# Cross-attention output evacuation: the high part read straight from PSUM on the Scalar engine, the raw copy moved to the Vector engine

A Trainium2 kernel in raw Bass, reviewed for correctness before it was run.

## The reference

~~~python
import numpy as np
import jax
import jax.numpy as jnp
def _softmax(x, axis=-1):
    return jax.nn.softmax(x, axis=axis)
def _gelu(x):
    return jax.nn.gelu(x, approximate=True)
def _silu(x):
    return jax.nn.silu(x)
def _sigmoid(x):
    return jax.nn.sigmoid(x)
def _layernorm(x, axis=-1, eps=1e-05):
    m = jnp.mean(x, axis=axis, keepdims=True)
    v = jnp.var(x, axis=axis, keepdims=True)
    return (x - m) / jnp.sqrt(v + eps)
def _scatter_add(tgt, idx, src, axis=0):
    return tgt.at[idx].add(src)
def _segment_sum(src, seg, n):
    return jax.ops.segment_sum(src, seg, n)
kernel_name = 'mk_decoder_preln_d1_seqx_r4_f8b758'
def setup_inputs(seed: int=0):
    np.random.seed(seed)
    _w = jnp.asarray
    def _rec_inputs():
        import jax
        import jax.numpy as jnp
        _rk = jax.random.key(seed)
        x = -0.0002928 + 1 * jax.random.normal(jax.random.fold_in(_rk, 1), (16, 128, 256), jnp.float32)
        _lenS = 128 - jax.random.randint(jax.random.fold_in(_rk, 7), (16,), 0, max(1, 128 // 4) + 1, jnp.int32)
        _lenS2 = 128 - jax.random.randint(jax.random.fold_in(_rk, 8), (16,), 0, max(1, 128 // 4) + 1, jnp.int32)
        _ctx_512P = jax.random.normal(jax.random.fold_in(_rk, 11), (16, 16, 128), jnp.float32)
        _ctx_512c = jax.random.dirichlet(jax.random.fold_in(_rk, 511), 0.3 * jnp.ones((16,), jnp.float32), (16, 128))
        _ctx_512t = jnp.einsum('bsk,bkd->bsd', _ctx_512c, _ctx_512P)
        _ctx_512t = _ctx_512t * jax.lax.rsqrt(jnp.mean(jnp.square(_ctx_512t)) + 1e-12) * 0.953939
        ctx_512 = -1.52775e-05 + 0.999936 * (_ctx_512t + 0.3 * jax.random.normal(jax.random.fold_in(_rk, 611), (16, 128, 128), jnp.float32))
        return (x, ctx_512)
    x, ctx_512 = _rec_inputs()
    def _L0_attn_setup():
        import jax, jax.numpy as jnp
        import numpy as np
        CLIP_VAL = 8
        FRACTION_BITS = 12
        SCALE = float(2 ** FRACTION_BITS)
        EPS = 1.0 / SCALE
        HEADS = 16
        DIM_HEAD = 64
        def make_fxp(x):
            c = CLIP_VAL - EPS
            x = jnp.clip(x, -c, c)
            return jnp.trunc(x * SCALE) / SCALE
        key = jax.random.key(seed)
        k1, k2, k3, k4 = jax.random.split(key, 4)
        B, N, D = (4, 512, 256)
        inner = HEADS * DIM_HEAD
        x = jax.random.normal(k1, (B, N, D), dtype=jnp.float32)
        w_qkv = jax.random.normal(k2, (3 * inner, D), dtype=jnp.float32) * D ** (-0.5)
        w_proj = jax.random.normal(k3, (D, inner), dtype=jnp.float32) * inner ** (-0.5)
        b_proj = jax.random.normal(k4, (D,), dtype=jnp.float32) * 0.01
        return {'x': x, 'w_qkv': w_qkv, 'w_proj': w_proj, 'b_proj': b_proj}
    _L0_attn_all = _L0_attn_setup()
    _L0_attn_in = {k: v for k, v in _L0_attn_all.items() if k in ('w_qkv', 'w_proj', 'b_proj')}
    del _L0_attn_all
    def _L0_xattn_setup():
        import jax, jax.numpy as jnp
        import numpy as np
        NUM_HEADS = 16
        HEAD_DIM = 64
        Q_DIM = 256
        KV_DIM = 128
        INNER = NUM_HEADS * HEAD_DIM
        key = jax.random.key(seed)
        ks = jax.random.split(key, 7)
        B, N, M = (32, 128, 512)
        q = jax.random.normal(ks[0], (B, N, Q_DIM), dtype=jnp.float32)
        kv = jax.random.normal(ks[1], (B, M, KV_DIM), dtype=jnp.float32)
        Wq = jax.random.normal(ks[2], (Q_DIM, INNER), dtype=jnp.float32) / np.sqrt(Q_DIM)
        Wk = jax.random.normal(ks[3], (KV_DIM, INNER), dtype=jnp.float32) / np.sqrt(KV_DIM)
        Wv = jax.random.normal(ks[4], (KV_DIM, INNER), dtype=jnp.float32) / np.sqrt(KV_DIM)
        Wo = jax.random.normal(ks[5], (INNER, Q_DIM), dtype=jnp.float32) / np.sqrt(INNER)
        bo = jax.random.normal(ks[6], (Q_DIM,), dtype=jnp.float32) * 0.01
        return {'q': q, 'kv': kv, 'Wq': Wq, 'Wk': Wk, 'Wv': Wv, 'Wo': Wo, 'bo': bo}
    _L0_xattn_all = _L0_xattn_setup()
    _L0_xattn_in = {k: v for k, v in _L0_xattn_all.items() if k in ('Wq', 'Wk', 'Wv', 'Wo', 'bo')}
    del _L0_xattn_all
    def _L0_ffn_setup():
        import jax, jax.numpy as jnp
        import numpy as np
        D_MODEL, D_FF, NUM_EXPERTS, RANK, TOP_K = (256, 1024, 8, 16, 2)
        B, S = (8, 512)
        def _expert_ffn(h, wi_w, wo_w, A, Bm):
            inter = jnp.einsum('bsd,fd->bsf', h, wi_w)
            lora = jnp.einsum('bsr,fr->bsf', jnp.einsum('bsd,rd->bsr', h, A), Bm)
            inter = jax.nn.relu(inter + lora)
            return jnp.einsum('bsf,df->bsd', inter, wo_w)
        key = jax.random.key(seed)
        ks = jax.random.split(key, 8)
        hidden_states = jax.random.normal(ks[0], (B, S, D_MODEL), dtype=jnp.float32)
        wi_w = jax.random.normal(ks[1], (D_FF, D_MODEL), dtype=jnp.float32) * (1.0 / np.sqrt(D_MODEL))
        wo_w = jax.random.normal(ks[2], (D_MODEL, D_FF), dtype=jnp.float32) * (1.0 / np.sqrt(D_FF))
        lora_As = jax.random.uniform(ks[3], (NUM_EXPERTS, RANK, D_MODEL), dtype=jnp.float32, minval=-1.0, maxval=1.0) / np.sqrt(D_MODEL)
        lora_Bs = jax.random.normal(ks[4], (NUM_EXPERTS, D_FF, RANK), dtype=jnp.float32) * 0.02
        top_k_indices = jnp.arange(TOP_K, dtype=jnp.int32)
        top_k_values = jax.random.uniform(ks[5], (TOP_K,), dtype=jnp.float32)
        return {'hidden_states': hidden_states, 'wi_w': wi_w, 'wo_w': wo_w, 'lora_As': lora_As, 'lora_Bs': lora_Bs, 'top_k_indices': top_k_indices, 'top_k_values': top_k_values}
    _L0_ffn_all = _L0_ffn_setup()
    _L0_ffn_in = {k: v for k, v in _L0_ffn_all.items() if k in ('wi_w', 'wo_w', 'lora_As', 'lora_Bs', 'top_k_indices', 'top_k_values')}
    del _L0_ffn_all
    return {'x': x, 'ctx_512': ctx_512, 'L0_attn_w_qkv': _L0_attn_in['w_qkv'], 'L0_attn_w_proj': _L0_attn_in['w_proj'], 'L0_attn_b_proj': _L0_attn_in['b_proj'], 'L0_xattn_Wq': _L0_xattn_in['Wq'], 'L0_xattn_Wk': _L0_xattn_in['Wk'], 'L0_xattn_Wv': _L0_xattn_in['Wv'], 'L0_xattn_Wo': _L0_xattn_in['Wo'], 'L0_xattn_bo': _L0_xattn_in['bo'], 'L0_ffn_wi_w': _L0_ffn_in['wi_w'], 'L0_ffn_wo_w': _L0_ffn_in['wo_w'], 'L0_ffn_lora_As': _L0_ffn_in['lora_As'], 'L0_ffn_lora_Bs': _L0_ffn_in['lora_Bs'], 'L0_ffn_top_k_indices': _L0_ffn_in['top_k_indices'], 'L0_ffn_top_k_values': _L0_ffn_in['top_k_values']}
def reference(x, ctx_512, L0_attn_w_qkv, L0_attn_w_proj, L0_attn_b_proj, L0_xattn_Wq, L0_xattn_Wk, L0_xattn_Wv, L0_xattn_Wo, L0_xattn_bo, L0_ffn_wi_w, L0_ffn_wo_w, L0_ffn_lora_As, L0_ffn_lora_Bs, L0_ffn_top_k_indices, L0_ffn_top_k_values):
    import jax
    import jax.numpy as jnp
    def _L0_attn_ref(x, w_qkv, w_proj, b_proj):
        import jax, jax.numpy as jnp
        import numpy as np
        CLIP_VAL = 8
        FRACTION_BITS = 12
        SCALE = float(2 ** FRACTION_BITS)
        EPS = 1.0 / SCALE
        HEADS = 16
        DIM_HEAD = 64
        def make_fxp(x):
            c = CLIP_VAL - EPS
            x = jnp.clip(x, -c, c)
            return jnp.trunc(x * SCALE) / SCALE
        B, N, D = x.shape
        h, d = (HEADS, DIM_HEAD)
        scale = d ** (-0.5)
        qkv = jnp.einsum('bnd,ed->bne', x, w_qkv)
        q, k, v = jnp.split(qkv, 3, axis=-1)
        tohd = lambda t: t.reshape(B, N, h, d).transpose(0, 2, 1, 3)
        q, k, v = (make_fxp(tohd(q)), make_fxp(tohd(k)), make_fxp(tohd(v)))
        dots = make_fxp(jnp.einsum('bhnd,bhmd->bhnm', q, k) * scale)
        attn = make_fxp(jax.nn.softmax(dots, axis=-1))
        attn = make_fxp(attn)
        out = make_fxp(jnp.einsum('bhnm,bhmd->bhnd', attn, v))
        out = out.transpose(0, 2, 1, 3).reshape(B, N, h * d)
        out = make_fxp(jnp.einsum('bne,de->bnd', out, w_proj) + b_proj)
        out = make_fxp(out)
        return out
    def _L0_xattn_ref(q, kv, Wq, Wk, Wv, Wo, bo):
        import jax, jax.numpy as jnp
        import numpy as np
        NUM_HEADS = 16
        HEAD_DIM = 64
        Q_DIM = 256
        KV_DIM = 128
        INNER = NUM_HEADS * HEAD_DIM
        B, N, _ = q.shape
        M = kv.shape[1]
        scale = HEAD_DIM ** (-0.5)
        qh = (q @ Wq).reshape(B, N, NUM_HEADS, HEAD_DIM).transpose(0, 2, 1, 3)
        kh = (kv @ Wk).reshape(B, M, NUM_HEADS, HEAD_DIM).transpose(0, 2, 1, 3)
        vh = (kv @ Wv).reshape(B, M, NUM_HEADS, HEAD_DIM).transpose(0, 2, 1, 3)
        scores = jnp.einsum('bhnd,bhmd->bhnm', qh, kh) * scale
        attn = jax.nn.softmax(scores, axis=-1)
        out = jnp.einsum('bhnm,bhmd->bhnd', attn, vh)
        out = out.transpose(0, 2, 1, 3).reshape(B, N, INNER)
        return out @ Wo + bo
    def _L0_ffn_ref(hidden_states, wi_w, wo_w, lora_As, lora_Bs, top_k_indices, top_k_values):
        import jax, jax.numpy as jnp
        import numpy as np
        D_MODEL, D_FF, NUM_EXPERTS, RANK, TOP_K = (256, 1024, 8, 16, 2)
        B, S = (8, 512)
        def _expert_ffn(h, wi_w, wo_w, A, Bm):
            inter = jnp.einsum('bsd,fd->bsf', h, wi_w)
            lora = jnp.einsum('bsr,fr->bsf', jnp.einsum('bsd,rd->bsr', h, A), Bm)
            inter = jax.nn.relu(inter + lora)
            return jnp.einsum('bsf,df->bsd', inter, wo_w)
        out = jnp.zeros_like(hidden_states)
        for k in range(top_k_values.shape[0]):
            A = jnp.take(lora_As, top_k_indices[k], axis=0)
            Bm = jnp.take(lora_Bs, top_k_indices[k], axis=0)
            out = out + top_k_values[k] * _expert_ffn(hidden_states, wi_w, wo_w, A, Bm)
        return out
    x = x + _L0_attn_ref(_layernorm(x, axis=-1), L0_attn_w_qkv, L0_attn_w_proj, L0_attn_b_proj)
    x = x + _L0_xattn_ref(_layernorm(x, axis=-1), ctx_512, L0_xattn_Wq, L0_xattn_Wk, L0_xattn_Wv, L0_xattn_Wo, L0_xattn_bo)
    x = x + _L0_ffn_ref(_layernorm(x, axis=-1), L0_ffn_wi_w, L0_ffn_wo_w, L0_ffn_lora_As, L0_ffn_lora_Bs, L0_ffn_top_k_indices, L0_ffn_top_k_values)
    return x
_drawn_inputs = setup_inputs
def setup_inputs(seed=0):
    import zlib
    import numpy as np
    out = dict(_drawn_inputs(seed))
    spreads = {}
    factors = {'L0_attn_b_proj': 7.223,
     'L0_xattn_bo': 6.913,
     'L0_ffn_lora_As': 2.825,
     'L0_ffn_lora_Bs': 2.81,
     'L0_ffn_top_k_values': 8.0}
    for name, (base, spread) in spreads.items():
        noise = np.random.default_rng([zlib.crc32(name.encode()), seed]).standard_normal(out[name].shape)
        drawn = base * np.exp(spread * noise) if base else spread * noise
        out[name] = jnp.asarray(drawn.astype(out[name].dtype))
    for name, factor in factors.items():
        out[name] = (out[name] * factor).astype(out[name].dtype)
    return out
~~~

## The kernel before

This version passed the check below.

Parts that the change does not touch are left out, as marked.

~~~python
import numpy as np
import concourse.bass as bass
from concourse import mybir
from concourse.alu_op_type import AluOpType as ALU
F32 = mybir.dt.float32
F32R = mybir.dt.float32r
BF16 = mybir.dt.bfloat16
I16 = mybir.dt.int16
I32 = mybir.dt.int32
ACT = mybir.ActivationFunctionType
AX = mybir.AxisListType.X
P = 128
B, NT, D = 16, 128, 256
H, DH = 16, 64
E = H * DH
F = 1024
CTX = 128
RANK = 16
GB = 4
G = B // GB
TOK = GB * NT
KD = D // P
NP = H // 2
NF = F // P
NQ = 4
STEP = 256
QW = E // NQ
FIX = 4096.0
GROW = 1.0 + 2.0 ** -22
LOW = -(8.0 * FIX - 1.0)
EPS = 1e-5
# ... lines 32 to 41 left out
BLOCKS = 3 * NP
LAG = 3
def build(nc, x, ctxT, wqk, wv, wp, b_proj, wB, bo, wiT, wdT, lora_A, lora_AT, lora_BT, top_i, top_v, out):
# ... lines 45 to 74 left out
    la0, _, nxt = place("la0", [96, D], F32R, at=nxt)
    o_raw, _, nxt = place("o_raw", [P, TOK], F32, at=nxt)
    assert nxt <= s_at
    o_sgn = sb("o_sgn", [P, TOK], BF16)
    aT_sb = sb("aT_sb", [P, 8, NT], F32)
    oT_hi = sb("oT_hi", [P, TOK], F32R)
    oT_lo = sb("oT_lo", [P, TOK], F32R)
    sgn = sb("sgn", [P, 2, TOK], BF16)
# ... lines 83 to 127 left out
    assert nxt <= region_b + 4 * 4 * E
    tile_hi, tile_lo = (oT2_hi, oT_hi), (oT2_lo, oT_lo)
    assert mem["at"] <= nc.sbuf_usable_end, mem["at"] - nc.sbuf_usable_end
    banks = [nc.alloc_psum_tensor(f"bank{i}", [P, 512], F32) for i in range(6)]
    pair = nc.alloc_psum_tensor("pair", [P, 1024], F32)
    banks += [pair[:, 0:512], pair[:, 512:1024]]
    o_pair = pair[:, :].rearrange("p (a f) -> p a f", a=2)[:, :, 0:TOK // 2]
    y_ps = banks[0:2]
    proj_ps = banks[2:4]
# ... lines 137 to 146 left out
    def sem(name):
        return nc.alloc_semaphore(name)
# ... lines 149 to 163 left out
    b_S, b_mx, b_e, b_rs, b_p, b_T = (sem(n) for n in ("b_S", "b_mx", "b_e", "b_rs", "b_p", "b_T"))
    b_pT, b_av, b_ohi, b_olo, b_pj = (sem(n) for n in ("b_pT", "b_av", "b_ohi", "b_olo", "b_pj"))
    b_half, b_raw = sem("b_half"), sem("b_raw")
    b_z, b_xb, b_x = sem("b_z"), sem("b_xb"), sem("b_x")
    g_la, g_la0, g_lb, cw_done = sem("g_la"), sem("g_la0"), sem("g_lb"), sem("cw_done")
# ... lines 169 to 187 left out
    LOW_ORDER = (("qk", 1), ("qk", 2), ("v", 1), ("qk", 3), ("qk", 4), ("v", 2), ("p", 0), ("qk", 5), ("p", 1),
# ... lines 189 to 205 left out
    with nc.Block() as block:
# ... lines 207 to 501 left out
        def _(pe):
# ... lines 503 to 562 left out
            def project_out(n, p, ready, done, weights, y_free, batches=range(GB)):
# ... lines 564 to 566 left out
                for b in batches:
                    first = p == 0 and b % 2 == 0
                    last = split3(y_ps[b // 2][:, (b % 2) * D:(b % 2 + 1) * D],
                                  [t[:, b * P:(b + 1) * P] for t in (oT_hi, oT_lo)],
                                  [w[:, p, :] for w in weights], first, p == NP - 1, skip_group_check=True)
                if GB - 1 in batches:
                    last.then_inc(done, 1)
            def a_scores(n, s, blk):
                wait(pe, a_fx, blk)
                wait(pe, a_si, 2 * n)
                for b in range(GB):
                    for hh in range(2):
                        last = pe.matmul(s_ps[hh][:, b * P:(b + 1) * P],
                                         q_sb[hh * DH:(hh + 1) * DH, s % 2, b * P:(b + 1) * P],
                                         k_sb[hh * DH:(hh + 1) * DH, s % 2, b * P:(b + 1) * P],
                                         start=True, stop=True)
                        if b == GB - 1:
                            last.then_inc(a_S, 1)
            def a_slot(g, s, first=False):
                n = NP * g + s
                lagged = not (first and s < LAG)
                if first and s == LAG:
                    pe.wait_ge(idb, 1)
                if lagged:
                    a_transpose(n - LAG, (s - LAG) % 2)
                def block(t, i):
                    if first and t > 0 and i == 0:
                        wait(pe, w_lo, low_count("qk", t))
                    a_block(g, 3 * t + i, [w[:, t, :, i, :] for w in (wqk_hi, wqk_lo)])
                if not (first and 0 < s <= LAG):
                    block(s, 0)
                block(s, 1)
                def project(batches=range(GB)):
                    if not (first and s <= LAG):
                        p = (s - LAG - 1) % NP
                        if first:
                            wait(pe, w_lo, low_count("p", p // 2))
                        project_out(n - LAG - 1, p, a_olo, a_pj, (wp_hi, wp_lo), (a_z, 2 * g), batches)
                project(range(GB) if s < NP - 1 else (0, 1, 2))
                if first and s == 0:
                    wait(pe, w0_lo, 2)
                elif first and s % 2 == 0:
                    wait(pe, w_lo, low_count("v", s // 2))
                a_rows(g, s)
                if s == NP - 1:
                    project((3,))
                if lagged:
                    p = (s - LAG) % NP
                    gg = g if s >= LAG else g - 1
                    a_attend(n - LAG, p, BLOCKS * gg + 6 * (p // 2) + 6)
                if s == NP - 1:
                    normed_T(g + 1, lambda: wait(pe, a_ri, BLOCKS * (g + 1)))
                if first and s < LAG:
                    block(s + 1, 0)
                a_scores(n, s, BLOCKS * g + 3 * s + 2)
            for b in range(GB):
                wait(pe, *((ln_xn, 1) if b == GB - 1 else (ln_x0, b + 1)))
                for kt in range(KD):
                    last = pe.transpose(proj_ps[kt][:, b * P:(b + 1) * P], xn[:, b, kt * P:(kt + 1) * P], ident[:, :])
                    if b == GB - 1:
                        last.then_inc(ln_T, 1)
            keep_busy(5)
            pe.wait_ge(w0_lo, 1)
            for s in range(NP):
                a_slot(0, s, first=True)
            with pe.Fori(1, G) as g:
                for s in range(NP):
                    a_slot(g, s)
            pe.wait_ge(wB_done, 6)
            def b_block(g, s, what):
                n = NP * g + s
                if what == "q":
                    out_ = first_qk_ps if opens_b(g, s) else q_ps
                    wait(pe, ln_lo, 2 * (G + g) + 2)
                    if opens_b(g, s):
                        wait(pe, b_k, n)
                    else:
                        wait(pe, b_raw, n - LAG)
                        if n == LAG:
                            pe.wait_ge(a_oi, NP * G)
                    for kt in range(KD):
                        last = split3(out_[:, :], [w[kt][:, s * P:(s + 1) * P] for w in (wq_hi, wq_lo)],
                                      [t[:, kt, :] for t in (xnT_hi, xnT_lo)], kt == 0, kt == KD - 1)
                elif what == "k":
                    out_ = first_qk_ps if opens_b(g, s) else k_ps
                    if opens_b(g, s):
                        wait(pe, b_q, n + 1)
                    elif n == LAG:
                        pe.wait_ge(a_aT, NP * G)
                    if s == 0:
                        wait(pe, b_clo, g + 1)
                    last = split3(out_[:, :], [w[:, s * P:(s + 1) * P] for w in (wk_hi, wk_lo)],
                                  [t[:, :] for t in (cT_hi, cT_lo)], True, True)
                else:
                    out_ = first_v_ps if opens_b(g, s) else v_ps
                    wait(pe, b_pT0, n - LAG + 1)
                    if s == 0:
                        wait(pe, b_clo, g + 1)
                    col = QW * (s // 2)
                    for i in range(2):
                        b = 2 * (s % 2) + i
                        last = split3(out_[:, i * QW:(i + 1) * QW], [t[:, b * P:(b + 1) * P] for t in (cT_hi, cT_lo)],
                                      [w[:, col:col + QW] for w in (wvB_hi, wvB_lo)], i == 0, True,
                                      skip_group_check=True)
                last.then_inc(b_blk, 1)
            def b_transpose(g, s, drain, merging):
                n = NP * g + s - LAG
                half = n % 2
                wait(pe, b_p, n + 1)
                if s > 0 and not drain:
                    wait(pe, b_v, NP * g + s)
                if n == 0:
                    pe.wait_ge(b_k, LAG)
                for hh in range(2):
                    out_ = (drain_pT_ps if drain else pT_ps)[hh]
                    if s == 0:
                        wait(pe, ln_lo, 2 * (G + g) + (2 if drain else hh + 1))
                    if hh == 0:
                        wait(pe, b_pT0, n)
                    else:
                        wait(pe, b_pT, n)
                        if drain and s == 0:
                            wait(pe, b_raw, n)
                        if merging and s > 3:
                            pe.wait_ge(m_sum, s - 3)
                    for b in range(GB):
                        last = pe.transpose(out_[:, b * P:(b + 1) * P], p_f[:, half, GB * hh + b, :], ident[:, :])
                last.then_inc(b_T, 1)
            def b_attend_quarters(n, p, v_count, step):
                if step == 0:
                    wait(pe, b_pT, n + 1)
                    wait(pe, b_v, v_count)
                    wait(pe, b_q, n + LAG + 1)
                    wait(pe, b_k, n + LAG + 1)
                else:
                    wait(pe, b_half, n + 1)
                for b in range(2):
                    for keys in range(2):
                        side = keys ^ step
                        for hh in range(2):
                            h0 = (2 * p + hh) * DH
                            at = slice(keys * DH, (keys + 1) * DH)
                            last = pe.matmul(o_pair[hh * DH:(hh + 1) * DH, side, b * P:(b + 1) * P],
                                             v_sb[at, 2 * side + b, h0:h0 + DH], aT_sb[at, GB * hh + 2 * side + b, :],
                                             start=step == 0 and b == 0, stop=step == 1, skip_group_check=True)
                last.then_inc((b_half, b_av)[step], 1)
            def b_scores_quarters(n, s):
                wait(pe, b_q, n + 1)
                wait(pe, b_k, n + 1)
                wait(pe, b_e, n)
                for b in range(GB):
                    for rows in range(2):
                        for hh in range(2):
                            at = b * P + rows * DH
                            last = pe.matmul(s_ps[hh][rows * DH:(rows + 1) * DH, b * P:(b + 1) * P],
                                             q_sb[hh * DH:(hh + 1) * DH, s % 2, at:at + DH],
                                             k_sb[hh * DH:(hh + 1) * DH, s % 2, b * P:(b + 1) * P],
                                             start=True, stop=True)
                            if b == GB - 1 and rows == 1:
                                last.then_inc(b_S, 1)
            def b_attend(n, p, v_count):
                wait(pe, b_pT, n + 1)
                wait(pe, b_v, v_count)
                wait(pe, b_raw, NP * G - LAG)
                wait(pe, b_olo, n)
                for b in range(GB):
                    for hh in range(2):
                        h0 = (2 * p + hh) * DH
                        last = pe.matmul(o_ps[hh * DH:(hh + 1) * DH, b * P:(b + 1) * P], v_sb[:, b, h0:h0 + DH],
                                         aT_sb[:, GB * hh + b, :], start=True, stop=True)
                last.then_inc(b_av, 1)
            def b_scores(g, n, s):
                wait(pe, b_q, n + 1)
                wait(pe, b_k, n + 1)
                if isinstance(n, int) and n == 0:
                    wait(pe, a_si, 2 * NP * G)
                wait(pe, b_e, n)
                for b in range(GB):
                    for hh in range(2):
                        last = pe.matmul(s_ps[hh][:, b * P:(b + 1) * P],
                                         q_sb[hh * DH:(hh + 1) * DH, s % 2, b * P:(b + 1) * P],
                                         k_sb[hh * DH:(hh + 1) * DH, s % 2, b * P:(b + 1) * P],
                                         start=True, stop=True)
                        if b == GB - 1:
                            last.then_inc(b_S, 1)
            def b_merge(c):
                if c == 0:
                    pe.wait_ge(g_la0, 3)
                    pe.wait_ge(g_lb, 4)
                kt, half = c // 2, c % 2
                pe.matmul(pT_ps[1][:, :], la0[:, kt * P:(kt + 1) * P], lb1T[:, half * TOK:(half + 1) * TOK],
                          start=True, stop=True).then_inc(m_mm, 1)
            def b_slot(g, s, first=False, drain=False, merging=False):
                n = NP * g + s
                lagged = not (first and s < LAG) and not (drain and s >= LAG)
                def transposes():
                    if opens_b(g, s):
                        a_transpose(NP * G + s - LAG, (s - LAG) % 2)
                    elif lagged:
                        b_transpose(g, s, drain, merging)
                def project(batches=range(GB)):
# ... lines 768 to 770 left out
                    else:
                        project_out(n - LAG - 1, p, b_olo, b_pj, (wo_hi, wo_lo),
                                    (a_z, 2 * G) if first else (b_z, 2 * g), batches)
                def attend():
# ... lines 775 to 839 left out
            def c_up(g, s):
                if isinstance(g, int) and g == 0:
                    pe.wait_ge(*(((b_e, NP * G),) * 2 + ((b_pT, NP * G), (b_olo, NP * G)))[s % 4])
                wait(pe, c_r1, NF * g + s - 3)
                for kt in range(KD):
# ... lines 845 to 901 left out
        def _(act):
# ... lines 903 to 905 left out
            for kind, raw_in in (("qk", ld_qk[0]), ("v", ld_v[0])):
                act.wait_ge(raw_in, 16)
                raw, hi, _ = low_part(kind, 0)
                nc.scalar.copy(hi, raw).then_inc(w0_hi, 1)
            def xnT_high(n):
                for kt in range(KD):
                    wait(act, ln_T, 2 * n + kt + 1)
                    nc.scalar.copy(xnT_hi[:, kt, :], proj_ps[kt][:, :]).then_inc(ln_hi, 1)
            def sign_of(g, m):
                wait(act, a_blk, BLOCKS * g + m + 1)
# ... lines 916 to 936 left out
            def a_out_high(n):
                wait(act, a_oi, n + 1)
                wait(act, a_pj, n)
                nc.scalar.copy(oT_hi[:, :], oi[:, :]).then_inc(a_ohi, 1)
            def a_slot(g, s, first=False):
                n = NP * g + s
# ... lines 943 to 970 left out
            def high_part(j):
                kind, i = LOW_ORDER[j]
                act.wait_ge({"qk": ld_qk, "v": ld_v}[kind][i], 16)
                raw, hi, _ = low_part(kind, i)
                nc.scalar.copy(hi, raw).then_inc(w1_hi, 1)
            xnT_high(0)
            high_part(0)
            high_part(1)
            sign_of(0, 0)
            for s in range(NP):
                a_slot(0, s, first=True)
            with act.Fori(1, G) as g:
                for s in range(NP):
                    a_slot(g, s)
            def b_y_out(g):
                wait(act, b_pj, NP * g)
                if isinstance(g, int) and g == G:
                    wait(act, b_x, 2 * g - 2)
                else:
                    wait(act, b_xb, 2 * g + 1)
                for j in range(2):
                    nc.scalar.copy(raw_b[:, j * TOK:(j + 1) * TOK], y_ps[j][:, :]).then_inc(b_z, 1)
            def merged_high(c):
                act.wait_ge(m_sum, c + 1)
                kt, half = c // 2, c % 2
                nc.scalar.copy(cw_hi[:, kt, half * TOK:(half + 1) * TOK],
                               cw_raw[:, kt, half * TOK:(half + 1) * TOK]).then_inc(m_hi, 1)
            def b_slot(g, s, first=False, drain=False, merging=False):
                n = NP * g + s
                lagged = not (first and s < LAG) and not (drain and s >= LAG)
                def exps(hh):
                    if hh == 0:
                        if first and s in (1, 2):
                            wait(act, a_p, NP * G - 2 + s)
                        wait(act, b_p, n - 2)
                        wait(act, b_rs, n - 1)
                    wait(act, b_mx, 2 * n - 1 + hh)
                    for t in range(GB * hh, GB * hh + GB):
                        last = nc.scalar.activation(e_sb[:, (s - 1) % 2, t, :], s_ps[hh][:, (t % 4) * P:(t % 4 + 1) * P], ACT.Exp,
                                                    bias=neg_max[:, t:t + 1], scale=-1.0,
                                                    accum_out=sums[:, t:t + 1])
                    if hh == 1:
                        last.then_inc(b_e, 1)
                ahead = not (first and s == 0) and not drain
                if not drain:
                    if ahead:
                        exps(0)
                    wait(act, b_S, 2 * n - 2)
                    wait(act, b_blk, BLOCKS * g + 3 * s + 1)
                    if first and s < 2:
                        wait(act, a_S, 2 * (NP * G + s) - 2)
                    nc.scalar.activation(q_sb[:, s % 2, :], (first_qk_ps if opens_b(g, s) else q_ps)[:, :], ACT.Copy,
                                         scale=-DH ** -0.5).then_inc(b_q, 1)
                if first and s < LAG:
                    a_weightsT(NP * G + s - LAG)
                if first and s == 0:
                    a_exp(NP * G - 1, 1, 0)
                    a_exp(NP * G - 1, 1, 1)
                if (not (first and s == 0)) and not (drain and s >= 1):
                    if not ahead:
                        exps(0)
                    exps(1)
                if drain and s == LAG:
                    b_y_out(g)
                if first and s < LAG:
                    a_out_sign(NP * G + s - LAG)
                    a_out_high(NP * G + s - LAG)
                if s == LAG and not first and not drain:
                    b_y_out(g)
                if merging and s in (3, 4, 5, 6):
                    merged_high(s - 3)
                if s == NP - 1 and not drain:
                    if g < G - 1:
                        act.wait_ge(ld_ctx, 16 * (g + 2))
                        act.wait_ge(b_blk, BLOCKS * (g + 1))
                        nc.scalar.copy(cT_hi[:, :], cT_raw[:, :]).then_inc(b_chi, 1)
                    xnT_high(G + g + 1)
                if lagged:
                    wait(act, b_av, n - LAG + 1)
                    if first and s == LAG:
                        wait(act, a_pj, NP * G)
                    if drain:
                        wait(act, b_pj, n - LAG)
                        nc.scalar.copy(oT_hi[:, :], o_ps[:, :]).then_inc(b_ohi, 1)
                    else:
                        wait(act, b_olo, n - LAG)
                        nc.scalar.copy(o_raw[:, :].rearrange("p (a f) -> p a f", a=2), o_pair).then_inc(b_raw, 1)
                        wait(act, b_pj, n - LAG)
                        wait(act, b_raw, n - LAG + 1)
                        nc.scalar.copy(oT_hi[:, :], o_raw[:, :]).then_inc(b_ohi, 1)
            for s in range(NP):
                b_slot(0, s, first=True)
            for s in range(NP):
                b_slot(1, s, merging=True)
            for g in range(2, G):
                for s in range(NP):
                    b_slot(g, s)
            def c_low_high(g):
                wait(act, c_t, g + 1)
                nc.scalar.copy(lowT[:, :], low_ps[0:96, :]).then_inc(c_thi, 1)
            for s in range(LAG):
                b_slot(G, s, drain=True)
                if s == 0:
                    c_low_high(0)
            def c_slot(g, s, first=False, last=False, drain=False):
                n = NF * g + s
                if s == NF - 1 and not last:
                    xnT_high(2 * G + g + 1)
                if not (first and s < 1) and not (drain and s >= 1):
                    p = (s - 1) % NF
                    wait(act, c_u2, n)
                    wait(act, c_g, n - 1)
                    nc.scalar.activation(relu1[:, :], up_ps[p % 4][:, :], ACT.Relu).then_inc(c_r1, 1)
                if s == 0 and not drain and not first:
                    c_low_high(g)
                if not (first and s < 1) and not (drain and s >= 1):
                    wait(act, c_g, n)
                    if first and s == 2:
                        wait(act, b_pj, NP * G)
                    wait(act, c_dn, n - 2)
                    nc.scalar.copy(tile_hi[p % 2][:, :], hid[:, p % 2, :]).then_inc(c_ghi, 1)
                if first and s == 1:
                    b_y_out(G)
            for s in range(NF):
                c_slot(0, s, first=True)
            with act.Fori(1, G - 1) as g:
                for s in range(NF):
                    c_slot(g, s)
            for s in range(NF):
                c_slot(G - 1, s, last=True)
            c_slot(G, 0, drain=True)
            for b in range(1, GB, 2):
                act.wait_ge(c_xb, b + 1)
                nc.scalar.dma_start(out[(G - 1) * GB + b], x_sb[:, (G - 1) * GB + b, :]).then_inc(out_done, 16)
        @block.vector
        def _(dve):
            V = nc.vector
            def norm_stats(n, g, batches=range(GB)):
                for b in batches:
                    i = V.bn_stats(bn_st[:, b, :], x_sb[:, bass.ds(g * GB + b, 1), :].rearrange("p a d -> p (a d)"))
                if GB - 1 in batches:
                    i.then_inc(ln_bn, 1)
            def add_last_rows(b):
                wait(dve, c_y, b + 1)
                xx = x_sb[:, (G - 1) * GB + b, :]
                V.tensor_tensor(xx, xx, last_ps[b][:, 0:D], ALU.add).then_inc(c_xb, 1)
            def add_rows(gp, j, z, done):
                xx = x_sb[:, bass.ds(gp * GB + 2 * j, 2), :].rearrange("p a d -> p (a d)")
                V.tensor_tensor(xx, xx, z, ALU.add).then_inc(done, 1)
            def norm_moments():
                for b in range(GB):
                    i = V.bn_aggr(mv[:, b, :], bn_st[:, b, :])
                i.then_inc(ln_mv, 1)
            def norm_apply(n, g, T_count, batches=range(GB)):
                wait(dve, T_count[0], T_count[1])
                wait(dve, g_rstd, n + 1)
                for b in batches:
                    i = V.tensor_scalar(xn[:, b, :], x_sb[:, bass.ds(g * GB + b, 1), :].rearrange("p a d -> p (a d)"),
                                        mv[:, b, 0:1], rstd[:, b:b + 1], ALU.subtract, ALU.mult)
                    if isinstance(n, int) and n == 0:
                        i.then_inc(*((ln_xn, 1) if b == GB - 1 else (ln_x0, 1)))
                if GB - 1 in batches and not (isinstance(n, int) and n == 0):
                    i.then_inc(ln_xn, 1)
            for b in range(GB):
                dve.wait_ge(ld_x0[b], 16)
                norm_stats(0, 0, (b,))
            dve.wait_ge(ln_bn, 1)
# ... lines 1138 to 1185 left out
            def a_out_low(n):
                wait(dve, a_pj, n)
                wait(dve, a_ohi, n + 1)
                V.tensor_tensor(oT_lo[:, :], oi[:, :], oT_hi[:, :].bitcast(F32), ALU.subtract).then_inc(a_olo, 1)
            def a_recip(n, half):
                wait(dve, a_e, 2 * n + 2)
# ... lines 1192 to 1217 left out
                lagged = not (first and s < LAG)
                qk(g, s, n, first and s <= LAG)
                if first and s == 2:
                    dve.wait_ge(ld_x[1], 16)
                if first and s == NP - 1:
                    dve.wait_ge(g_bias, 1)
                    for loaded in ld_x[2:]:
                        dve.wait_ge(loaded, 16)
                between_groups(g, s, first)
                stats_done = s == (3 if first else 1)
                if stats_done:
                    wait(dve, ln_bn, g + 2)
                to_int(g, 3 * s + 2)
                if stats_done:
                    norm_moments()
                if not first:
                    wait(dve, a_av, v_free(g, s))
                if lagged:
                    a_out(n - LAG)
                clipped(g, 3 * s + 2, v_rows(s), ri[:, s % 2, :].rearrange("p (a c) -> p a c", a=2), 1.0)
                if s == NP - 1:
                    xnT_low(g + 1)
                if not (first and s == 0):
                    a_recip(n - 1, (s - 1) % 2)
                if lagged:
                    a_out_low(n - LAG)
                if first and s < LAG:
                    early_q(g, s + 1, n + 1)
                for i in range(2):
                    wait(dve, a_ssgn, 2 * n + i + 1)
                    V.scalar_tensor_tensor(si[:, i, :], s_sgn[:, i, :], -0.5, s_ps[i][:, :], ALU.mult,
                                           ALU.add).then_inc(a_si, 1)
                if not (first and s < LAG):
                    limited(n)
            xnT_low(0)
            dve.wait_ge(w0_hi, 2)
            raw, hi, lo = low_part("v", 0)
            V.tensor_tensor(lo, raw, hi.bitcast(F32), ALU.subtract).then_inc(w0_lo, 1)
            dve.wait_ge(g_const, 4)
            V.tensor_copy(ident_b[:, :], ident[:, :]).then_inc(idb, 1)
            early_q(0, 0, 0)
            for s in range(NP):
                a_slot(0, s, first=True)
            with dve.Fori(1, G) as g:
                for s in range(NP):
                    a_slot(g, s)
            def c_expert0(g, s, n):
                wait(dve, c_u, n + 1)
                wait(dve, c_g, n - 1)
                V.tensor_scalar(hid0[:, s % 2, :], up_ps[s % 4][:, :], 0.0, top_sb[:, 0:1], ALU.max,
                                ALU.mult).then_inc(c_g0, 1)
            def b_v_rows(g, s):
                wait(dve, b_blk, BLOCKS * g + 3 * s + (2 if opens_b(g, s) else 3))
                V.tensor_copy(v_rows(s), (first_v_ps if opens_b(g, s) else v_ps)[:, :].rearrange("p (a c) -> p a c", a=2)).then_inc(b_v, 1)
            def merged_sum(c):
                if c == 0:
                    dve.wait_ge(ld_wi, 16)
                dve.wait_ge(m_mm, c + 1)
                kt, cols = merge_chunk(c)
                w = cw_raw[:, kt, cols].rearrange("p a f -> p (a f)")
                V.tensor_tensor(w, w, pT_ps[1][:, :], ALU.add).then_inc(m_sum, 1)
            def b_k_rows(g, s):
                n = NP * g + s
                if isinstance(n, int) and n < 2:
                    wait(dve, a_S, 2 * (NP * G + s) - 2)
                wait(dve, b_S, 2 * n - 2)
                wait(dve, b_blk, BLOCKS * g + 3 * s + (3 if opens_b(g, s) else 2))
                V.tensor_copy(k_sb[:, s % 2, :], (first_qk_ps if opens_b(g, s) else k_ps)[:, :]).then_inc(b_k, 1)
            def low_rows(n, attended):
                wait(dve, b_ohi, n + 1)
                V.tensor_tensor(oT_lo[:, :], attended[:, :], oT_hi[:, :].bitcast(F32), ALU.subtract).then_inc(b_olo, 1)
            def b_slot(g, s, first=False, drain=False, merging=False):
                n = NP * g + s
                lagged = not (first and s < LAG) and not (drain and s >= LAG)
                if (not (first and s == 0)) and not (drain and s >= 1):
                    for hh in range(2):
                        wait(dve, b_S, 2 * n - 1 + hh)
                        half = slice(GB * hh, GB * hh + GB)
                        V.tensor_reduce(neg_max[:, half], s_ps[hh][:, :].rearrange("p (a t) -> p a t", a=GB), AX,
                                        ALU.min).then_inc(b_mx, 1)
                if first and 1 <= s < LAG:
                    a_out_low(NP * G + s - 1 - LAG)
                if drain and s == 0:
                    low_rows(n - LAG - 1, o_raw)
                if lagged:
                    wait(dve, b_T, n - LAG + 1)
                    if first and s == LAG:
                        wait(dve, a_av, NP * G)
                    wait(dve, b_av, n - LAG)
                    for hh in range(2):
                        V.tensor_copy(aT_sb[:, GB * hh:GB * hh + GB, :].rearrange("p a t -> p (a t)"),
                                      (drain_pT_ps if drain else pT_ps)[hh][:, :]).then_inc((b_pT0, b_pT)[hh], 1)
                if first and s == LAG:
                    a_out_low(NP * G - 1)
                elif lagged and not drain:
                    low_rows(n - LAG - 1, o_raw)
                if drain and s == LAG - 1:
                    for up in range(2):
                        c_expert0(0, up, up)
                def values():
                    if first:
                        wait(dve, a_av, v_free(G, s))
                    else:
                        wait(dve, b_av, v_free(g, s))
                    b_v_rows(g, s)
                def between():
                    if s == 4:
                        wait(dve, ln_bn, G + g + 2)
                    if s == 1 and not first:
                        dve.wait_ge(a_x, 2 * G + 2)
                    if s in (1, 2 if first else 3):
                        norm_stats(G + g + 1, (g + 1) % G, (0, 1) if s == 1 else (2, 3))
                    if s == 4:
                        norm_moments()
                    if s in (5, 6):
                        norm_apply(G + g + 1, (g + 1) % G, (ln_T, 2 * (G + g) + 2), (0, 1) if s == 5 else (2, 3))
                    if first and s in (4, 7):
                        round_y(G, (s - 4) // 3)
                if opens_b(g, s):
                    values()
                    between()
                    b_k_rows(g, s)
                elif not drain:
                    b_k_rows(g, s)
                    values()
                if first and s == 0:
                    a_recip(NP * G - 1, 1)
                if (not (first and s == 0)) and not (drain and s >= 1):
                    wait(dve, b_e, n)
                    if first and s in (1, 2):
                        wait(dve, a_rsc, NP * G - 2 + s)
                    wait(dve, b_p, n - 2)
                    V.reciprocal(rsum[:, (s - 1) % 2, :], sums[:, :]).then_inc(b_rs, 1)
                if not opens_b(g, s) and not drain:
                    if merging and s in (3, 4, 5, 6):
                        merged_sum(s - 3)
                    between()
                if first and s < LAG:
                    a_out(NP * G + s - LAG)
                if first and s == LAG:
                    y_out(G)
                if drain and lagged:
                    low_rows(n - LAG, o_ps)
                if s == NP - 1 and not drain and g < G - 1:
                    dve.wait_ge(b_chi, g + 2)
                    V.tensor_tensor(cT_lo[:, :], cT_raw[:, :], cT_hi[:, :].bitcast(F32), ALU.subtract).then_inc(b_clo, 1)
                if s == NP - 1:
                    xnT_low(G + g + 1)
                if not first and not drain and s == 7:
                    wait(dve, b_x, 2 * g)
            for s in range(NP):
                b_slot(0, s, first=True)
            for s in range(NP):
                b_slot(1, s, merging=True)
            for g in range(2, G):
# ... lines 1373 to 1430 left out
INPUTS = ["x", "ctx_512", "L0_attn_w_qkv", "L0_attn_w_proj", "L0_attn_b_proj", "L0_xattn_Wq", "L0_xattn_Wk",
          "L0_xattn_Wv", "L0_xattn_Wo", "L0_xattn_bo", "L0_ffn_wi_w", "L0_ffn_wo_w", "L0_ffn_lora_As",
          "L0_ffn_lora_Bs", "L0_ffn_top_k_indices", "L0_ffn_top_k_values"]
def kernel(**inputs):
# ... lines 1435 to 1459 left out
    for name, a in laid_out.items():
        a = np.ascontiguousarray(a)
        arrays[f"in_{name}"] = a
        args.append(nc.dram_tensor(f"in_{name}", a.shape, mybir.dt.from_np(a.dtype), kind="ExternalInput").ap())
    out = nc.dram_tensor("out", (B, NT, D), F32, kind="ExternalOutput").ap()
# ... lines 1465 to 1468 left out
~~~

## The change

The attention output in `o_pair` used to be copied twice on the Scalar engine, first to `o_raw` and then from there to `oT_hi`. The change lets the Scalar engine round `o_pair` directly into `oT_hi`, and gives the raw fp32 copy to the Vector engine, between the two score reductions of the next slot. The Tensor engine now waits on both `b_raw` and `b_ohi` before it reuses those banks. This takes one 512-column copy and one self-wait off the Scalar engine in every slot.

~~~diff
--- before.py
+++ after.py
@@ -641,8 +641,9 @@
                     if opens_b(g, s):
                         wait(pe, b_k, n)
                     else:
                         wait(pe, b_raw, n - LAG)
+                        wait(pe, b_ohi, n - LAG)
                         if n == LAG:
                             pe.wait_ge(a_oi, NP * G)
                     for kt in range(KD):
                         last = split3(out_[:, :], [w[kt][:, s * P:(s + 1) * P] for w in (wq_hi, wq_lo)],
@@ -686,8 +687,9 @@
                     else:
                         wait(pe, b_pT, n)
                         if drain and s == 0:
                             wait(pe, b_raw, n)
+                            wait(pe, b_ohi, n)
                         if merging and s > 3:
                             pe.wait_ge(m_sum, s - 3)
                     for b in range(GB):
                         last = pe.transpose(out_[:, b * P:(b + 1) * P], p_f[:, half, GB * hh + b, :], ident[:, :])
@@ -1052,13 +1054,10 @@
                     if drain:
                         wait(act, b_pj, n - LAG)
                         nc.scalar.copy(oT_hi[:, :], o_ps[:, :]).then_inc(b_ohi, 1)
                     else:
-                        wait(act, b_olo, n - LAG)
-                        nc.scalar.copy(o_raw[:, :].rearrange("p (a f) -> p a f", a=2), o_pair).then_inc(b_raw, 1)
                         wait(act, b_pj, n - LAG)
-                        wait(act, b_raw, n - LAG + 1)
-                        nc.scalar.copy(oT_hi[:, :], o_raw[:, :]).then_inc(b_ohi, 1)
+                        nc.scalar.copy(oT_hi[:, :].rearrange("p (a f) -> p a f", a=2), o_pair).then_inc(b_ohi, 1)
             for s in range(NP):
                 b_slot(0, s, first=True)
             for s in range(NP):
                 b_slot(1, s, merging=True)
@@ -1291,8 +1290,12 @@
                 lagged = not (first and s < LAG) and not (drain and s >= LAG)
                 if (not (first and s == 0)) and not (drain and s >= 1):
                     for hh in range(2):
                         wait(dve, b_S, 2 * n - 1 + hh)
+                        if hh == 1 and n > LAG:
+                            wait(dve, b_av, n - LAG)
+                            wait(dve, b_olo, n - LAG - 1)
+                            V.tensor_copy(o_raw[:, :].rearrange("p (a f) -> p a f", a=2), o_pair).then_inc(b_raw, 1)
                         half = slice(GB * hh, GB * hh + GB)
                         V.tensor_reduce(neg_max[:, half], s_ps[hh][:, :].rearrange("p (a t) -> p a t", a=GB), AX,
                                         ALU.min).then_inc(b_mx, 1)
                 if first and 1 <= s < LAG:
~~~

## The check

The check is the build for the chip, then a run in the instruction-level simulator with its race detector on. The run must end, and the outputs must be finite and agree with the reference within bounds. The ways it can end:

A. it passes
B. a data race: two accesses to the same memory (SBUF, PSUM or DRAM) that nothing orders, a PSUM bank conflict among them
C. a semaphore race: a wait that different increments can meet, or an increment or clear that is not ordered with a wait and can change what the wait sees
D. deadlock or hang: instructions wait on each other for ever, whether the build finds the cycle, the simulator stops, or the run times out
E. NaN or inf turns up in an output or on the way
F. wrong values: finite, but they differ from the reference by more than the check allows
G. a read of memory that was never written or still holds another tile's data, or an access out of bounds
H. the build refuses the kernel: no space, an operand or instruction that the hardware rules do not allow, or a check of the builder such as low-precision accumulation
I. the chip stops the program with an error

## The review, before the run

Numbers used: G = 4, NP = 8, LAG = 3, so NP*G = 32. On Scalar and Vector the drain slots are n = 32 to 34.

**Counts.** `b_raw` was incremented on Scalar for n = 3..31, which is 29 times. The Vector copy runs under `hh == 1 and n > LAG`, for n = 4..32. The outer test still admits drain slot 0, so this is also 29. At slot n it copies index n-4, the index that `low_rows(n - LAG - 1, o_raw)` consumes. `b_ohi` still gets one increment per index. The drain transposes wait for 29 on both semaphores, and both reach it. The visible phase-B loops use Python integers, so `n > LAG` is legal.

**Deadlock.** The q block of slot n now needs Vector work from slot n. That work needs `b_S` = 2n, `b_av` = n-3 and `b_olo` = n-4. The scores and attention belong to Tensor slot n-1, and the last `low_rows` to Vector slot n-1. `b_ohi` = n-3 needs `b_pj` = n-4, from the projection in Tensor slot n-1. In drain slot 0 the copy precedes Vector's `b_T` wait. No cycle is visible, though part of the Tensor slot order is not shown.

**`oT_hi` overwrite.** Scalar dropped `wait(act, b_olo, n - LAG)`. `b_pj` = n-3 comes after the projection of index n-4, whose ready semaphore is `b_olo`, so Vector's read is covered transitively. The drain branch already relied on this.

**PSUM reuse by the Tensor engine.** The q block and drain transposes wait for both readers. `b_attend` waits `b_raw` = 29 and `b_olo` = n, and the latter implies `b_ohi`. These are closed.

**Shapes and numerics.** `o_pair` is [128, 2, 256], and both destinations are 512 columns viewed as (a f). `oT_hi` rounds the same fp32 values as before, so the high/low split is unchanged.

**`o_raw`, Vector to Vector.** The writer is now `V.tensor_copy(o_raw..., o_pair).then_inc(b_raw, 1)`. The reader is `low_rows` on the same engine, whose only wait is `wait(dve, b_ohi, n + 1)`. Scalar's `b_ohi` copy no longer depends on `b_raw`, so it says nothing about this write.

In a normal slot, `wait(dve, b_T, n - LAG + 1)` stands between them. It helps only if the Tensor engine passes its `b_raw` wait in the q block before the transposes, an order not shown.

In drain slot 0 (n = 32) there is no such help. Vector issues the copy, then the `hh == 1` reduction, then `low_rows(28, o_raw)`, all before its `b_T` wait. The wait there is `b_ohi` ≥ 29, met by Scalar at the end of slot 31. No semaphore path runs from the copy's completion to the read.

The old code guarded the same pair on Scalar with `wait(act, b_raw, n - LAG + 1)`. Vector likewise waits on its own `ln_bn` before `norm_moments`. The Trainium skill's page on VectorE says the pipeline drain does not make a same-engine read-after-write safe. It also reports that one intervening Vector op cured the measured staleness, but that is timing and gives a race detector no ordering edge.

**`o_pair`, Scalar against Vector.** For index k, Scalar waits `b_av` = k+1 and `b_pj` = k. Vector waits `b_av` = k+1, `b_olo` = k and the scores. Neither waits for the other, so both may read the same two banks on all 128 partitions at once. The Trainium skill's PSUM page counts read against read by two engines on one bank and quadrant as a collision. Previously Scalar was the only reader. Whether the simulator reports read against read is uncertain, but it is a second unordered pair.

**`o_raw` overwrite.** `wait(dve, b_olo, n - LAG - 1)` protects the previous read. This is safe.

**Least trusted place:** `low_rows(n - LAG - 1, o_raw)` at drain slot 0, which lacks a wait on `b_raw`. Next is the pair of `o_pair` readers. A pass requires the detector to accept engine order on Vector and also concurrent bank reads.

A 21%, B 70%, C 1%, D 4%, E 0.5%, F 1.5%, G 0.5%, H 1%, I 0.5%

Forecast: B

## The result

The version failed with a data race.

~~~text
PsumBankConflict: PSUM bank conflict (core 0): Activation READ(pair) and the earlier DVE READ(pair) both use PSUM bank 6, partitions 0-31, and nothing orders them: the earlier instruction is DVE instruction #528 and engine Activation is only synchronized with DVE instructions through #522. Two engines may not access one 2048-byte PSUM bank within the same 32-partition quadrant at the same time, reads included and whether or not their bytes overlap (here partitions 0-127 on DVE and 0-127 on Activation): the bank is one single-ported RAM per partition and the hardware does not arbitrate. On trn2 the NEFF runs to completion and NRT reports TRAINIUM_NC_ERROR_TYPE_PSUM_COLLISION (NRT_EXEC_COMPLETED_WITH_ERR, code 1004), a colliding read can return corrupted data and a colliding Activation or DVE write is mostly dropped; measured for every pairing of a PE write, an Activation read or write and a DVE read or write in one block, clean across quadrants and across banks. Order the two with a semaphore wait, or put them on different banks. (neuron-cc's scheduler fences such pairs, in a pass concourse does not run; Tile serializes the accesses to each PSUM bank.)
Prior Instruction I-8527 : DVE TensorCopy wait:S[b_av]>=1 out=[dt.float32@o_raw_74_set:[[512, 128], [1, 512]]] in=[dt.float32@pair_set:[[1024, 128], [512, 2], [1, 256]]]  update:S[b_raw]++1
Current Instruction I-6867 : ACT TensorCopy wait:S[a_pj]>=32 out=[dt.float32r@oT_hi_77_set:[[512, 128], [1, 512]]] in=[dt.float32@pair_set:[[1024, 128], [512, 2], [1, 256]]]  update:S[b_ohi]++1
~~~

## The repair

A later version passed the same check. Against the failing version:

~~~diff
--- before.py
+++ after.py
@@ -636,19 +636,18 @@
             def b_block(g, s, what):
                 n = NP * g + s
                 if what == "q":
                     out_ = first_qk_ps if opens_b(g, s) else q_ps
                     wait(pe, ln_lo, 2 * (G + g) + 2)
                     if opens_b(g, s):
                         wait(pe, b_k, n)
                     else:
                         wait(pe, b_raw, n - LAG)
-                        wait(pe, b_ohi, n - LAG)
                         if n == LAG:
                             pe.wait_ge(a_oi, NP * G)
                     for kt in range(KD):
                         last = split3(out_[:, :], [w[kt][:, s * P:(s + 1) * P] for w in (wq_hi, wq_lo)],
                                       [t[:, kt, :] for t in (xnT_hi, xnT_lo)], kt == 0, kt == KD - 1)
                 elif what == "k":
                     out_ = first_qk_ps if opens_b(g, s) else k_ps
                     if opens_b(g, s):
                         wait(pe, b_q, n + 1)
@@ -682,19 +681,18 @@
                     out_ = (drain_pT_ps if drain else pT_ps)[hh]
                     if s == 0:
                         wait(pe, ln_lo, 2 * (G + g) + (2 if drain else hh + 1))
                     if hh == 0:
                         wait(pe, b_pT0, n)
                     else:
                         wait(pe, b_pT, n)
                         if drain and s == 0:
                             wait(pe, b_raw, n)
-                            wait(pe, b_ohi, n)
                         if merging and s > 3:
                             pe.wait_ge(m_sum, s - 3)
                     for b in range(GB):
                         last = pe.transpose(out_[:, b * P:(b + 1) * P], p_f[:, half, GB * hh + b, :], ident[:, :])
                 last.then_inc(b_T, 1)
             def b_attend_quarters(n, p, v_count, step):
                 if step == 0:
                     wait(pe, b_pT, n + 1)
                     wait(pe, b_v, v_count)
@@ -1050,19 +1048,20 @@
                 if lagged:
                     wait(act, b_av, n - LAG + 1)
                     if first and s == LAG:
                         wait(act, a_pj, NP * G)
                     if drain:
                         wait(act, b_pj, n - LAG)
                         nc.scalar.copy(oT_hi[:, :], o_ps[:, :]).then_inc(b_ohi, 1)
                     else:
                         wait(act, b_pj, n - LAG)
-                        nc.scalar.copy(oT_hi[:, :].rearrange("p (a f) -> p a f", a=2), o_pair).then_inc(b_ohi, 1)
+                        wait(act, b_raw, n - LAG + 1)
+                        nc.scalar.copy(oT_hi[:, :], o_raw[:, :]).then_inc(b_ohi, 1)
             for s in range(NP):
                 b_slot(0, s, first=True)
             for s in range(NP):
                 b_slot(1, s, merging=True)
             for g in range(2, G):
                 for s in range(NP):
                     b_slot(g, s)
             def c_low_high(g):
                 wait(act, c_t, g + 1)
~~~

## Which parts matter

Each of these was run through the same check:

- only the part of the repair at lines 645 to 645 (from `wait(pe, b_ohi, n - LAG)`) of the failing version: failed with a data race, as before
- only the part of the repair at lines 691 to 691 (from `wait(pe, b_ohi, n)`) of the failing version: failed with a data race, as before
- only the part of the repair at lines 1059 to 1059 (from `nc.scalar.copy(oT_hi[:, :].rearrange("p (a f) -> p a f", a=2), o_pair)`) of the failing version: passed the check

## Why

The fault is that `o_pair` gained a second reader on another engine, and nothing orders the two readers. `o_pair` is columns 0 to 255 of each half of `pair`. Six single banks are allocated before it, which fits the tool's "bank 6" for the first half.

Scalar's new line is `nc.scalar.copy(oT_hi[:, :].rearrange("p (a f) -> p a f", a=2), o_pair).then_inc(b_ohi, 1)`. Vector's new line is `V.tensor_copy(o_raw[:, :].rearrange("p (a f) -> p a f", a=2), o_pair).then_inc(b_raw, 1)`. Before the change only Scalar read `o_pair` here, and everything else read `o_raw` or `oT_hi`.

The reported pair is the first use, index 0:

- **Scalar, slot n = 3.** It runs under `first and s == LAG`. The waits are `b_av` ≥ n-LAG+1 = 1, then `a_pj` ≥ NP*G = 32, and `b_pj` ≥ 0, which orders nothing. The message shows the copy with `S[a_pj]>=32`.
- **Vector, slot n = 4.** This is the first slot with `n > LAG`. The waits are `b_S` ≥ 2*4-1+1 = 8, then `b_av` ≥ n-LAG = 1, and `b_olo` ≥ 0. The message shows `S[b_av]>=1`.

The `b_S` ≥ 8 wait does not put Scalar's copy first. It means the scores of n = 3 are done. These need `b_q` ≥ 4 and `b_e` ≥ 3, and Scalar issues both in slot 3 ahead of its copy of `o_pair`. In the other direction, Scalar waits on nothing that follows Vector's copy. The tool agrees: Scalar "is only synchronized with DVE instructions through #522", while the copy is #528.

The two waits added on the Tensor engine, together with the older `b_raw` waits beside them, order its later writes after both reads. They put nothing between the two reads.

The repair's effective part is on Scalar: `wait(act, b_raw, n - LAG + 1)` followed by `nc.scalar.copy(oT_hi[:, :], o_raw[:, :]).then_inc(b_ohi, 1)`. Run alone, that part passed. Vector is then the only reader of `o_pair` in these slots, and Scalar reads SBUF after Vector's copy has completed. This removes the conflict itself and does not merely silence the checker.

It adds no cycle. At n = 3 the wait is for Vector's copy in slot 4, which needs scores whose Scalar inputs were issued earlier in slot 3.

Removing the two `b_ohi` waits, at lines 645 and 691, cures nothing. Each removal alone failed as before. With Scalar off `o_pair`, `b_raw` alone covers the reuse of those banks, so the waits are surplus but harmless.

The repair keeps part of the saving: the PSUM copy stays on Vector, while Scalar gets its self-made `o_raw` wait back as a cross-engine one.

One matter is not settled. In the failing version, `low_rows(n - LAG - 1, o_raw)` on Vector read `o_raw` with no direct wait on Vector's own `b_raw`. Its `b_ohi` wait did not depend on the `b_raw` increment of the same index. The effective part also closes that, since `b_ohi` now follows `b_raw`. No run isolates it, so whether it would have been reported separately is unknown. Keeping both `o_pair` readers and only adding the `b_raw` wait on Scalar would order the reported pair; not run.

## On a chip

Yes, if the two copies read the same bank at the same time: the Trainium skill's PSUM page records ScalarE and VectorE reads of one bank and quadrant as raising `PSUM_COLLISION`, with status 1004 and mostly wrong data in the readers. Whether they overlap in this kernel's timing on a chip is not shown, but the code does nothing to prevent it.

## The review in hindsight

The forecast of B was right, and the review named the reported pair: "Neither waits for the other, so both may read the same two banks on all 128 partitions at once." The step that found it was listing, for index k, what each reader of `o_pair` waits on and finding no edge either way.

Two real flaws remain. It ranked this pair second, behind `low_rows(n - LAG - 1, o_raw)` at drain slot 0. That place is n = 32, while the two `o_pair` reads first meet at Scalar slot 3 and Vector slot 4. Placing both suspicions on the slot count would have put the bank conflict first.

It also listed "and the scores" among Vector's waits without following them. `b_S` ≥ 8 leads back to `b_q` and `b_e`, which Scalar issues before its copy in slot 3. That chain closes one hidden path that could have ordered the pair, and it was readable in the code.

The doubt "Whether the simulator reports read against read is uncertain" was fair as far as the cited page goes, since that page describes the chip and not the simulator. The check's own wording lists a PSUM bank conflict under B, and the run showed that reads are included.

## What to carry to other kernels

When a change moves one of two PSUM evacuations to another engine, check the two readers against each other as well as against the next writer, because reads by two engines on one bank and quadrant at the same time collide. Waits on the writer for both readers do not order the readers. Follow each wait's semaphore back to where the other engine issued it, and see whether that point is before or after the access in question. The form that passed here has one PSUM reader that copies to SBUF, with the second engine waiting on that copy's semaphore and reading SBUF. The next overwrite of that SBUF buffer then has to be checked against its readers too.
